# A change to a kernel

A Trainium2 kernel in raw Bass. Each change is traced through the code before it is run; then its result is given, and at the end why.

## The inputs

The reference program's inputs, by name, type and shape:

~~~text
x: float32 [8, 128, 512]
itok_B_2_6: int32 [8]
L0_cond_W_gate: float32 [1376, 512]
L0_cond_W_up: float32 [1376, 512]
L0_cond_W_down: float32 [512, 1376]
L0_cond_A_gate: float32 [1, 16, 16, 512]
L0_cond_B_gate: float32 [1, 16, 1376, 16]
L0_cond_A_up: float32 [1, 16, 16, 512]
L0_cond_B_up: float32 [1, 16, 1376, 16]
L0_cond_A_down: float32 [1, 16, 16, 1376]
L0_cond_B_down: float32 [1, 16, 512, 16]
L0_ffn_ln_w: float32 [512]
L0_ffn_gate_w: float32 [1792, 512]
L0_ffn_up_w: float32 [1792, 512]
L0_ffn_down_w: float32 [512, 1792]
~~~

## The kernel

This version passes the check below.

~~~python
from contextlib import ExitStack
import concourse.bass as bass
from concourse import mybir
TOK, H, R, RANK, B = 1024, 512, 16, 16, 8
P = 128
KT = H // P
FC, FF = 11, 14
NT = FC + FF
PAIRS = B // 2
CH = 512
PT = 2 * P
KS = 96
CR = 1376 - (FC - 1) * P
SHORT = 1
ORDER_B = [ft for ft in range(FC) if ft != SHORT] + [SHORT]
ORDER_E = list(range(FF))
NORM_EPS = 1e-5
LORA_SCALE = 0.5
WARM = 12
B_CUTS = (0, 3 * 2 * P, 5 * 2 * P, FC * 2 * P)
def build(nc, xT_in, x_in, idx_in, wgu_in, wd_in, agu_in, bgu_in, ad_in, bd_in, lnw_in, out):
    f32, f32r, i32 = mybir.dt.float32, mybir.dt.float32r, mybir.dt.int32
    ALU, ACT = mybir.AluOpType, mybir.ActivationFunctionType
    ds = bass.ds
    ctx = ExitStack()
    with ctx:
        def sb(name, shape, dt, where=ctx):
            return where.enter_context(nc.sbuf_tensor(name, shape, dt))
        def sem(name):
            return ctx.enter_context(nc.semaphore(name))
        raw_gu = sb("raw_gu", [P, 2, 2, H], f32)
        raw_d = sb("raw_d", [P, 2, H], f32)
        wgu = sb("wgu", [P, 2, 2, 2, H], f32r)
        xT = sb("xT", [P, 2, KT, TOK], f32r)
        wd = sb("wd", [P, FF * 2 * H], f32r)
        pb = sb("pb", [P, FF * 2 * PT], f32r)
        tok = sb("tok", [P, 4, H], f32)
        silu = sb("silu", [P, 2, CH], f32)
        tadd = sb("tadd", [32, PT], f32)
        tsum = sb("tsum", [32, PT], f32)
        own = sb("own", [P, 4], f32)
        ident = sb("ident", [P, P], f32)
        lnw = sb("lnw", [P, KT], f32)
        stat = sb("stat", [P, 8], f32)
        idx = sb("idx", [1, B], i32)
        with ExitStack() as early:
            act_c = sb("act_c", [P, FC * TOK], f32, early)
            ad = sb("ad", [P, FC, P], f32r, early)
            ad_raw = sb("ad_raw", [P, B, FC * RANK], f32, early)
        act_f = sb("act_f", [P, FF * TOK], f32)
        wd_t = wd[:, :].rearrange("p (t s h) -> p t s h", t=FF, s=2)
        pb_t = pb[:, :].rearrange("p (t s n) -> p t s n", t=FF, s=2)
        wsh = wd[:, 3 * 2 * H:11 * 2 * H].rearrange("p (q g s k m) -> p q g s k m", q=PAIRS, g=2, s=2, k=KT)
        stack = wd[0:KS, 11 * 2 * H:13 * 2 * H].rearrange("p (y q m) -> p y q m", y=2, q=PAIRS)
        bgu = pb[:, 0:4 * FC * P].rearrange("p (s m) -> p s m", s=2)
        tgu01 = wd[0:KS, 13 * 2 * H:14 * 2 * H].rearrange("p (q g n) -> p q g n", q=2, g=2)
        tgu23 = pb[0:KS, 12 * 2 * PT:14 * 2 * PT].rearrange("p (q g n) -> p q g n", q=2, g=2)
        tgu_chunk = (tgu01, tgu23)
        def tgu(q):
            return tgu_chunk[q // 2][:, q % 2]
        def t_rows(chunk, row, g, b):
            return tgu_chunk[chunk][row:row + 32, :, g, b * P:b * P + P]
        ad_hl = ad[:, :, :].rearrange("p t (s b r) -> p t s b r", s=2, b=4)
        agu_raw = act_c[:, 3 * TOK:4 * TOK].rearrange("p (b g k r) -> p b g k r", b=B, g=2, k=KT)
        bgu_raw = act_c[:, 4 * TOK:4 * TOK + 2 * FC * P]
        x_raw = act_c[:, 7 * TOK:11 * TOK].rearrange("p (k n) -> p k n", k=KT)
        bd_raw = raw_gu[CR:P, :, :, :].rearrange("p y g h -> p (y g) h")
        bank = [ctx.enter_context(nc.psum_tensor(f"bank{i}", [P, CH], f32)) for i in range(8)]
        T_BANK = bank[4]
        Y_BANK = [bank[5], bank[7]]
        TR_BANK = bank[6]
        Z_BANK = [bank[4], bank[5]]
        def t_psum(chunk, g, b):
            return bank[4 + 2 * chunk + g][CR:P, :].rearrange("p (q b n) -> p q b n", q=2, b=2)[:, :, b, :]
        s_idx = sem("idx_loaded")
        s_lnw = sem("lnw_loaded")
        s_const = sem("consts_made")
        s_memset = sem("memset_done")
        s_x_ld = [[sem(f"x_loaded_{c}{k}") for k in range(KT if c == 0 else 2)] for c in range(2)]
        s_w0_ld = [sem("gate0_loaded"), sem("up0_loaded")]
        s_w_ld = [sem("w_loaded_even"), sem("w_loaded_odd")]
        s_wd_ld = [sem("wd_loaded_even"), sem("wd_loaded_odd")]
        s_agu_ld, s_bgu_ld = [sem(f"agu_loaded_{q}") for q in range(PAIRS)], [sem("bgu_loaded_0"), sem("bgu_loaded_1")]
        s_ad_ld, s_bd_ld = sem("ad_loaded"), sem("bd_loaded")
        s_st_a, s_st_v = sem("stack_by_scalar"), sem("stack_by_vector")
        s_hi = {n: sem(f"{n}_hi") for n in ("x", "w", "wd", "agu", "bgu", "ad", "bd", "act", "nx", "t")}
        s_split = {n: sem(f"{n}_split") for n in ("x", "w", "wd", "agu", "bgu", "ad", "bd", "act", "nx")}
        s_gate, s_up = sem("gate_ready"), sem("up_ready")
        s_silu, s_act = sem("silu_done"), sem("act_done")
        s_t, s_tadd, s_tsum, s_tsplit = (sem(n) for n in ("t_ready", "tadd_done", "tsum_done", "t_split"))
        s_pb_used = sem("act_pair_used")
        s_y = sem("y_ready")
        s_ss, s_var, s_std, s_inv = (sem(n) for n in ("squares_done", "var_done", "std_done", "inv_done"))
        s_newton = sem("newton_steps")
        s_warm = sem("warm_operand_made")
        s_tcopy = sem("t_copied")
        s_proj0 = sem("tile_0_projected")
        s_kept = [sem("short_chunk_0_kept"), sem("short_chunk_1_kept")]
        s_gsum, s_usum = sem("short_gate_summed"), sem("short_up_summed")
        s_y_taken = sem("y_taken")
        s_tr, s_nraw = sem("transposed"), sem("nraw_done")
        s_xr_ld, s_out = [sem("xrow_loaded_0"), sem("xrow_loaded_1")], [sem("out_stored_0"), sem("out_stored_1")]
        block = ctx.enter_context(nc.Block())
        def v32(ap):
            return ap.bitcast(f32)
        short_raw = raw_gu[:, 1, :, :].rearrange("p g (k m) -> p g k m", k=KT)[:, :, :, 0:CR]
        kept = act_c[0:CR, TOK:3 * TOK].rearrange("p (g n) -> p g n", g=2)
        def a_part(b, part):
            col = CR + RANK * (b % 2)
            return wsh[:, b // 2, :, part, :, col:col + RANK]
        def w_loads(i, c):
            return i + (c + 1) // 2
        def wd_loads(i, c):
            return i + c // 2 + 1
        def over_tiles(eng, first, last, body):
            twos = (last - first + 1) // 2
            if twos > 1:
                with eng.Fori(0, twos) as i:
                    body(i, first)
                    body(i, first + 1)
                first += 2 * twos
            for c in range(first, last + 1):
                body(0, c)
        @block.sync
        def _(sp):
            def load_w(i, c):
                n = 2 * i + c
                if isinstance(n, int) and n == 2:
                    sp.wait_ge(s_split["w"], 2)
                elif not (isinstance(n, int) and n < 2):
                    sp.wait_ge(s_split["w"], 2 * n)
                sp.dma_start(raw_gu[:, c % 2, :, :], wgu_in[ds(n, 1), :, :].rearrange(
                    "o p (g f) -> (o p) g f", g=2)).then_inc(s_w_ld[c % 2], 16)
            def load_wd(i, c):
                n = 2 * i + c
                if not (isinstance(n, int) and n < 2):
                    sp.wait_ge(s_split["wd"], n - 1)
                sp.dma_start(raw_d[:, c % 2, :], wd_in[ds(n, 1), :, :].rearrange(
                    "o p h -> (o p) h")).then_inc(s_wd_ld[c % 2], 16)
            sp.dma_start(idx[:, :], idx_in[:, :]).then_inc(s_idx, 16)
            sp.dma_start(raw_gu[:, 0, 0, :], wgu_in[0, :, 0:H]).then_inc(s_w0_ld[0], 16)
            for k in range(KT):
                sp.dma_start(x_raw[:, k, 0:CH], xT_in[:, k, 0:CH]).then_inc(s_x_ld[0][k], 16)
            sp.dma_start(raw_gu[:, 0, 1, :], wgu_in[0, :, H:2 * H]).then_inc(s_w0_ld[1], 16)
            for k in range(0, KT, 2):
                sp.dma_start(x_raw[:, k:k + 2, CH:TOK], xT_in[:, k:k + 2, CH:TOK]).then_inc(s_x_ld[1][k // 2], 16)
            load_w(0, 1)
            sp.wait_ge(s_idx, 16)
            which = []
            for b in range(B):
                which.append(sp.value_load(idx[0:1, b:b + 1], min_val=0, max_val=R - 1))
                sp.dma_start(agu_raw[:, b], agu_in[ds(which[b], 1)].rearrange(
                    "o p (g k r) -> (o p) g k r", g=2, k=KT)).then_inc(s_agu_ld[b // 2], 16)
            def load_b(part, lo, hi):
                for b in range(B):
                    sp.dma_start(bgu_raw[RANK * b:RANK * b + RANK, lo:hi],
                                 bgu_in[ds(which[b], 1), :, lo:hi].rearrange("o r m -> (o r) m")
                                 ).then_inc(s_bgu_ld[part], 16)
            load_w(0, 2)
            load_b(0, 0, B_CUTS[1])
            load_b(1, B_CUTS[1], B_CUTS[3])
            load_wd(0, 0)
            load_wd(0, 1)
            sp.dma_start(lnw[:, :], lnw_in[:, :]).then_inc(s_lnw, 16)
            def tile_loads(i, c):
                load_w(i, c + 1)
                load_wd(i, c)
            over_tiles(sp, 2, FC - 2, tile_loads)
            load_w(0, FC)
            for b in range(B):
                sp.dma_start(ad_raw[:, b, :], ad_in[ds(which[b], 1)].rearrange("o p f -> (o p) f")
                             ).then_inc(s_ad_ld, 16)
            load_wd(0, FC - 1)
            sp.wait_ge(s_split["w"], 2 * FC + 4)
            for b in range(B):
                row = RANK * (b % 2)
                sp.dma_start(bd_raw[row:row + RANK, b // 2, :],
                             bd_in[ds(which[b], 1)].rearrange("o r h -> (o r) h")).then_inc(s_bd_ld, 16)
            sp.wait_ge(s_split["bd"], 2)
            load_w(0, FC + 1)
            load_wd(0, FC)
            sp.wait_ge(s_split["bd"], PAIRS)
            over_tiles(sp, FC + 1, NT - 2, tile_loads)
            load_wd(0, NT - 1)
            for t in range(2):
                sp.wait_ge(s_y_taken, 8)
                sp.dma_start(tok[:, 2 + t, :], x_in[t * P:t * P + P, :]).then_inc(s_xr_ld[t], 16)
            def store(q, t):
                sp.wait_ge(s_y_taken, 2 * q + t + 9)
                sp.dma_start(out[ds(q * PT + t * P, P), :], tok[:, 2 + t, :]).then_inc(s_out[t], 16)
            with sp.Fori(0, PAIRS - 1) as q:
                for t in range(2):
                    store(q, t)
                    sp.wait_ge(s_out[t], 16 * q + 16)
                    sp.dma_start(tok[:, 2 + t, :], x_in[ds(q * PT + PT + t * P, P), :]).then_inc(s_xr_ld[t], 16)
            for t in range(2):
                store(PAIRS - 1, t)
            for t in range(2):
                sp.wait_ge(s_out[t], 16 * PAIRS)
        @block.gpsimd
        def _(pool):
            nc.gpsimd.memset(ident[:, :], 0.0).then_inc(s_memset, 1)
            nc.gpsimd.memset(own[:, :], LORA_SCALE).then_inc(s_memset, 1)
            nc.gpsimd.memset(v32(ad[:, :, :]), 0.0).then_inc(s_const, 1)
            pool.wait_ge(s_memset, 2)
            nc.gpsimd.affine_select(out=ident[:, :], in_=ident[:, :], compare_op=ALU.not_equal, fill=1.0,
                                    base=0, pattern=[[-1, P]], channel_multiplier=1).then_inc(s_const, 1)
            for col, row in ((0, 0), (2, CR)):
                first, second = own[:, col:col + 1], own[:, col + 1:col + 2]
                nc.gpsimd.affine_select(out=first, in_=first, compare_op=ALU.is_ge, fill=0.0, base=row + RANK - 1,
                                        pattern=[[0, 1]], channel_multiplier=-1).then_inc(s_const, 1)
                nc.gpsimd.affine_select(out=second, in_=second, compare_op=ALU.is_ge, fill=0.0, base=-row - RANK,
                                        pattern=[[0, 1]], channel_multiplier=1).then_inc(s_const, 1)
        @block.scalar
        def _(a):
            def hi(name, out, raw):
                nc.scalar.activation(out, raw, ACT.Copy).then_inc(s_hi[name], 1)
            def hi_x(c):
                for k in range(KT):
                    if c == 0 or k % 2 == 0:
                        a.wait_ge(s_x_ld[c][k // (1 + c)], 16)
                    hi("x", xT[:, 0, k, c * CH:(c + 1) * CH], x_raw[:, k, c * CH:(c + 1) * CH])
            def hi_w(i, c):
                a.wait_ge(s_w_ld[c % 2], 16 * w_loads(i, c))
                if not (isinstance(i, int) and c <= 2):
                    a.wait_ge(s_up, 4 * i + 2 * c - 2)
                for g in range(2):
                    hi("w", wgu[:, c % 2, g, 0, :], raw_gu[:, c % 2, g, :])
            def stack_b(i, c):
                for q in range(PAIRS):
                    ins = nc.scalar.activation(stack[0:32, c % 2, q], v32(bgu[32 * q:32 * q + 32, 0, ds(
                        (2 * i + c) * 2 * P, 2 * P)]), ACT.Copy)
                ins.then_inc(s_st_a, 1)
            def hi_b(part):
                cols = slice(B_CUTS[part], B_CUTS[part + 1])
                if part < 2:
                    a.wait_ge(s_bgu_ld[part], 16 * B)
                hi("bgu", bgu[:, 0, cols], bgu_raw[:, cols])
            def hi_wd(i, c, base, rows=P):
                a.wait_ge(s_wd_ld[c % 2], 16 * wd_loads(i, c))
                hi("wd", wd[0:rows, ds((2 * i + c - base) * 2 * H, H)], raw_d[0:rows, c % 2, :])
            def do_silu(i, c, chunk):
                n = 2 * i + c
                a.wait_ge(s_gate, 2 * n + chunk + 1)
                if not (isinstance(n, int) and n < 1):
                    a.wait_ge(s_act, 2 * n - 2 + chunk + 1)
                nc.scalar.activation(silu[:, chunk, :], bank[2 * chunk][:, :], ACT.Silu).then_inc(s_silu, 1)
            def t_gate_up(chunk):
                for g in range(2):
                    a.wait_ge(s_t, 4 * chunk + g + 3)
                    for b in range(2):
                        ins = nc.scalar.activation(t_rows(chunk, 0, g, b), t_psum(chunk, g, b), ACT.Copy,
                                                   scale=own[CR:P, b + 2:b + 3])
                    ins.then_inc(s_hi["t"], 1)
                a.wait_ge(s_hi["t"], 2 * chunk + 2)
                nc.scalar.activation(tgu_chunk[chunk][32:64], v32(tgu_chunk[chunk][0:32]), ACT.Copy
                                     ).then_inc(s_tcopy, 1)
            def act_pair(q, places, act, before):
                order = ORDER_E if act is act_f else ORDER_B
                for at in places:
                    ft = order[at]
                    if before is not None and at == len(order) - 1:
                        a.wait_ge(s_y, 2 * q + (8 if act is act_f else 0))
                    elif before is not None:
                        a.wait_ge(s_pb_used, before + at + 1)
                    rows = CR if act is act_c and ft == SHORT else P
                    hi("act", pb_t[0:rows, ft, 0, :], act[0:rows, ds(q * PT + ft * TOK, PT)])
            def ad_pair(q):
                for b in range(2):
                    ins = nc.scalar.activation(ad_hl[:, :, 0, b, :], ad_raw[:, ds(2 * q + b, 1), :].rearrange(
                        "p o (t r) -> p (o t) r", r=RANK), ACT.Copy)
                ins.then_inc(s_hi["ad"], 1)
            a.wait_ge(s_warm, 2)
            nc.scalar.activation(stat[:, 1:2], stat[:, 0:1], ACT.Silu).then_inc(s_var, 1)
            a.wait_ge(s_w0_ld[0], 16)
            hi("w", wgu[:, 0, 0, 0, :], raw_gu[:, 0, 0, :])
            hi_x(0)
            a.wait_ge(s_w0_ld[1], 16)
            hi("w", wgu[:, 0, 1, 0, :], raw_gu[:, 0, 1, :])
            hi_x(1)
            def hi_short(q):
                a.wait_ge(s_w_ld[1], 16)
                hi("w", wsh[:, q, :, 0, :, 0:CR], short_raw)
                a.wait_ge(s_agu_ld[q], 32)
                for b in (2 * q, 2 * q + 1):
                    hi("agu", a_part(b, 0), agu_raw[:, b])
            for q in range(PAIRS):
                hi_short(q)
            a.wait_ge(s_proj0, 1)
            hi_w(0, 2)
            def short_silu(chunk):
                a.wait_ge(s_gsum, chunk + 1)
                a.wait_ge(s_act, chunk + 1)
                nc.scalar.activation(silu[0:CR, chunk, :], kept[:, 0, chunk * CH:chunk * CH + CH], ACT.Silu
                                     ).then_inc(s_silu, 1)
            hi_b(0)
            a.wait_ge(s_hi["bgu"], 1)
            stack_b(0, 0)
            a.wait_ge(s_const, 6)
            t_gate_up(0)
            stack_b(0, 1)
            do_silu(0, 0, 0)
            hi_wd(0, 0, 0)
            hi_wd(0, 1, 0, CR)
            t_gate_up(1)
            for g in range(2):
                ins = nc.scalar.activation(kept[:, g, CH:TOK], bank[6 + g][0:CR, :], ACT.Copy)
            ins.then_inc(s_kept[1], 1)
            a.wait_ge(s_up, 2)
            stack_b(0, 2)
            do_silu(0, 0, 1)
            hi_b(1)
            short_silu(0)
            short_silu(1)
            def tile(i, c, base):
                hi_w(i, c + 1)
                if base == 0:
                    stack_b(i, c + 1)
                hi_wd(i, c, base)
                do_silu(i, c, 0)
                do_silu(i, c, 1)
            a.wait_ge(s_hi["bgu"], 2)
            tile(0, 2, 0)
            hi_b(2)
            a.wait_ge(s_hi["bgu"], 3)
            over_tiles(a, 3, FC - 2, lambda i, c: tile(i, c, 0))
            hi_w(0, FC)
            hi_wd(0, FC - 1, 0)
            do_silu(0, FC - 1, 0)
            a.wait_ge(s_st_a, FC)
            a.wait_ge(s_st_v, FC)
            a.wait_ge(s_ad_ld, 16 * B)
            ad_pair(0)
            a.wait_ge(s_act, 2 * FC - 1)
            act_pair(0, range(FC), act_c, None)
            do_silu(0, FC - 1, 1)
            a.wait_ge(s_bd_ld, 16 * B)
            def norm(q, t):
                m = 2 * q + t
                a.wait_ge(s_y, m + 1)
                nc.scalar.activation(silu[:, 0, :], Y_BANK[t][:, :], ACT.Square,
                                     accum_out=stat[:, 0:1]).then_inc(s_ss, 1)
                a.wait_ge(s_var, m + 2)
                nc.scalar.activation(stat[:, 2:3], stat[:, 1:2], ACT.Sqrt).then_inc(s_std, 1)
            def hi_nx(q, t):
                m = 2 * q + t
                a.wait_ge(s_nraw, m + 1)
                hi("nx", xT[:, 0, :, ds(m * P, P)], silu[:, 1, :].rearrange("p (k n) -> p k n", k=KT))
            def pair_b(q, last):
                a.wait_ge(s_t, 2 * PAIRS + q + 1)
                nc.scalar.activation(tadd[:, :], T_BANK[64:96, 0:PT], ACT.Copy).then_inc(s_tadd, 1)
                hi("bd", wd_t[CR:P, SHORT, 0, :], bd_raw[:, ds(q, 1), :].rearrange("p o h -> p (o h)"))
                a.wait_ge(s_tsum, q + 1)
                for b in range(2):
                    half = slice(b * P, b * P + P)
                    ins = nc.scalar.activation(pb_t[CR:P, SHORT, 0, half], tsum[:, half], ACT.Copy,
                                               scale=own[0:32, b:b + 1])
                ins.then_inc(s_hi["t"], 1)
                if not last:
                    ad_pair(q + 1)
                    act_pair(q + 1, range(0, 4), act_c, q * (FC - 1))
                norm(q, 0)
                if not last:
                    act_pair(q + 1, range(4, FC), act_c, q * (FC - 1))
                norm(q, 1)
                hi_nx(q, 0)
                hi_nx(q, 1)
            with a.Fori(0, PAIRS - 1) as q:
                pair_b(q, False)
            pair_b(PAIRS - 1, True)
            do_silu(0, FC, 0)
            hi_w(0, FC + 1)
            hi_wd(0, FC, FC)
            do_silu(0, FC, 1)
            over_tiles(a, FC + 1, NT - 2, lambda i, c: tile(i, c, FC))
            hi_wd(0, NT - 1, FC)
            do_silu(0, NT - 1, 0)
            a.wait_ge(s_act, 2 * NT - 1)
            act_pair(0, range(FF), act_f, None)
            do_silu(0, NT - 1, 1)
            a.wait_ge(s_act, 2 * NT)
            with a.Fori(1, PAIRS) as q:
                act_pair(q, range(FF), act_f, PAIRS * (FC - 1) + (q - 1) * (FF - 1))
        @block.vector
        def _(v):
            def sub(out, raw, part):
                return nc.vector.tensor_tensor(out, raw, v32(part), ALU.subtract)
            def lo(name, count, out, raw, part):
                v.wait_ge(s_hi[name], count)
                sub(out, raw, part).then_inc(s_split[name], 1)
            def lo_x(c):
                for k in range(KT):
                    cols = slice(c * CH, (c + 1) * CH)
                    lo("x", KT * c + k + 1, xT[:, 1, k, cols], x_raw[:, k, cols], xT[:, 0, k, cols])
            def lo_w(i, c, g):
                count = 4 * i + 2 * c + g + (1 if isinstance(i, int) and c == 0 else 3)
                lo("w", count, wgu[:, c % 2, g, 1, :], raw_gu[:, c % 2, g, :],
                   wgu[:, c % 2, g, 0, :])
            def stack_b(i, c):
                if not (isinstance(i, int) and c < 2):
                    v.wait_ge(s_up, 4 * i + 2 * c - 2)
                for row, part in ((32, 1), (64, 0)):
                    for q in range(PAIRS):
                        ins = nc.vector.tensor_copy(stack[row:row + 32, c % 2, q], v32(bgu[
                            32 * q:32 * q + 32, part, ds((2 * i + c) * 2 * P, 2 * P)]))
                ins.then_inc(s_st_v, 1)
            def lo_b(part):
                cols = slice(B_CUTS[part], B_CUTS[part + 1])
                lo("bgu", part + 1, bgu[:, 1, cols], bgu_raw[:, cols], bgu[:, 0, cols])
            def lo_wd(i, c, base, rows=P):
                n = 2 * i + c
                at = (n - base) * 2 * H
                lo("wd", n + 1, wd[0:rows, ds(at + H, H)], raw_d[0:rows, c % 2, :], wd[0:rows, ds(at, H)])
            def do_act(i, c, chunk, act, base):
                n = 2 * i + c
                v.wait_ge(s_up, 2 * n + chunk + 1)
                v.wait_ge(s_silu, 2 * n + chunk + 1)
                nc.vector.tensor_tensor(act[:, ds((n - base) * TOK + chunk * CH, CH)], silu[:, chunk, :],
                                        bank[2 * chunk + 1][:, :], ALU.mult).then_inc(s_act, 1)
            def act_pair(q, places, act, count):
                order = ORDER_E if act is act_f else ORDER_B
                for at in places:
                    ft = order[at]
                    rows = CR if act is act_c and ft == SHORT else P
                    lo("act", count + at + 1, pb_t[0:rows, ft, 1, :], act[0:rows, ds(q * PT + ft * TOK, PT)],
                       pb_t[0:rows, ft, 0, :])
            def ad_pair(q):
                v.wait_ge(s_hi["ad"], q + 1)
                for b in range(2):
                    ins = sub(ad_hl[:, :, 1, b, :], ad_raw[:, ds(2 * q + b, 1), :].rearrange(
                        "p o (t r) -> p (o t) r", r=RANK), ad_hl[:, :, 0, b, :])
                ins.then_inc(s_split["ad"], 1)
            nc.vector.memset(v32(pb[:, 0:P]), 0.0).then_inc(s_warm, 1)
            nc.vector.memset(stat[:, :], 0.0).then_inc(s_warm, 1)
            lo_w(0, 0, 0)
            lo_x(0)
            lo_w(0, 0, 1)
            lo_x(1)
            def lo_short(q):
                lo("w", 3 + q, wsh[:, q, :, 1, :, 0:CR], short_raw, wsh[:, q, :, 0, :, 0:CR])
                for b in (2 * q, 2 * q + 1):
                    lo("agu", b + 1, a_part(b, 1), agu_raw[:, b], a_part(b, 0))
            def t_gate_up(chunk):
                for g in range(2):
                    v.wait_ge(s_hi["t"], 2 * chunk + g + 1)
                    for b in range(2):
                        ins = nc.vector.scalar_tensor_tensor(
                            t_rows(chunk, 64, g, b), t_psum(chunk, g, b), own[CR:P, b + 2:b + 3],
                            v32(t_rows(chunk, 0, g, b)), ALU.mult, ALU.subtract)
                ins.then_inc(s_tsplit, 1)
            def short_sums(chunk):
                cols = slice(chunk * CH, chunk * CH + CH)
                for g, ready, done in ((0, s_gate, s_gsum), (1, s_up, s_usum)):
                    v.wait_ge(ready, chunk + 3)
                    nc.vector.tensor_tensor(kept[:, g, cols], kept[:, g, cols], bank[4 + 2 * chunk + g][0:CR, :],
                                            ALU.add).then_inc(done, 1)
            def short_act(chunk):
                v.wait_ge(s_silu, chunk + 3)
                v.wait_ge(s_usum, chunk + 1)
                nc.vector.tensor_tensor(act_c[0:CR, TOK + chunk * CH:TOK + chunk * CH + CH], silu[0:CR, chunk, :],
                                        kept[:, 1, chunk * CH:chunk * CH + CH], ALU.mult).then_inc(s_act, 1)
            for q in range(PAIRS):
                lo_short(q)
            lo_w(0, 2, 0)
            lo_w(0, 2, 1)
            lo_b(0)
            v.wait_ge(s_split["bgu"], 1)
            stack_b(0, 0)
            v.wait_ge(s_const, 6)
            t_gate_up(0)
            stack_b(0, 1)
            for g in range(2):
                ins = nc.vector.tensor_copy(kept[:, g, 0:CH], bank[4 + g][0:CR, :])
            ins.then_inc(s_kept[0], 1)
            do_act(0, 0, 0, act_c, 0)
            t_gate_up(1)
            lo_wd(0, 0, 0)
            lo_wd(0, 1, 0, CR)
            stack_b(0, 2)
            do_act(0, 0, 1, act_c, 0)
            short_sums(0)
            short_sums(1)
            short_act(0)
            short_act(1)
            def tile(i, c, act, base):
                lo_w(i, c + 1, 0)
                lo_w(i, c + 1, 1)
                if base == 0:
                    stack_b(i, c + 1)
                lo_wd(i, c, base)
                do_act(i, c, 0, act, base)
                do_act(i, c, 1, act, base)
            lo_w(0, 3, 0)
            lo_w(0, 3, 1)
            lo_b(1)
            v.wait_ge(s_split["bgu"], 2)
            stack_b(0, 3)
            lo_wd(0, 2, 0)
            do_act(0, 2, 0, act_c, 0)
            do_act(0, 2, 1, act_c, 0)
            lo_b(2)
            v.wait_ge(s_split["bgu"], 3)
            over_tiles(v, 3, FC - 2, lambda i, c: tile(i, c, act_c, 0))
            lo_w(0, FC, 0)
            lo_w(0, FC, 1)
            lo_wd(0, FC - 1, 0)
            do_act(0, FC - 1, 0, act_c, 0)
            ad_pair(0)
            act_pair(0, range(FC), act_c, 0)
            do_act(0, FC - 1, 1, act_c, 0)
            v.wait_ge(s_lnw, 16)
            def norm(q, t):
                m = 2 * q + t
                v.wait_ge(s_ss, m + 1)
                nc.vector.tensor_scalar(stat[:, 1:2], stat[:, 0:1], 1.0 / H, NORM_EPS, ALU.mult, ALU.add
                                        ).then_inc(s_var, 1)
                v.wait_ge(s_std, m + 1)
                nc.vector.reciprocal(stat[:, 3:4], stat[:, 2:3]).then_inc(s_inv, 1)
                v.wait_ge(s_inv, m + 1)
                steps = [
                    lambda: nc.vector.tensor_scalar(stat[:, 4:5], stat[:, 3:4], stat[:, 3:4], stat[:, 1:2],
                                                    ALU.mult, ALU.mult),
                    lambda: nc.vector.tensor_scalar(stat[:, 5:6], stat[:, 4:5], -0.5, 1.5, ALU.mult, ALU.add),
                    lambda: nc.vector.tensor_tensor(stat[:, 6:7], stat[:, 3:4], stat[:, 5:6], ALU.mult),
                ]
                for k, step in enumerate(steps):
                    step().then_inc(s_newton, 1)
                    v.wait_ge(s_newton, 3 * m + k + 1)
                nc.vector.tensor_scalar(tok[:, t, :], Y_BANK[t][:, :], stat[:, 6:7], None, ALU.mult
                                        ).then_inc(s_y_taken, 1)
            def lo_nx(q, t):
                m = 2 * q + t
                raw = silu[:, 1, :].rearrange("p (k n) -> p k n", k=KT)
                v.wait_ge(s_tr, m + 1)
                if t == 1:
                    v.wait_ge(s_split["nx"], m)
                nc.vector.tensor_tensor(raw, TR_BANK[:, :].rearrange("p (k n) -> p k n", k=KT),
                                        lnw[:, :].unsqueeze(2).to_broadcast([P, KT, P]), ALU.mult
                                        ).then_inc(s_nraw, 1)
                lo("nx", m + 1, xT[:, 1, :, ds(m * P, P)], raw, xT[:, 0, :, ds(m * P, P)])
            def pair_b(q, last):
                v.wait_ge(s_tadd, q + 1)
                nc.vector.tensor_tensor(tsum[:, :], T_BANK[0:32, 0:PT], tadd[:, :], ALU.add).then_inc(s_tsum, 1)
                lo("bd", q + 1, wd_t[CR:P, SHORT, 1, :], bd_raw[:, ds(q, 1), :].rearrange("p o h -> p (o h)"),
                   wd_t[CR:P, SHORT, 0, :])
                v.wait_ge(s_hi["t"], q + 5)
                v.wait_ge(s_tsum, q + 1)
                for b in range(2):
                    half = slice(b * P, b * P + P)
                    ins = nc.vector.scalar_tensor_tensor(pb_t[CR:P, SHORT, 1, half], tsum[:, half], own[0:32, b:b + 1],
                                                         v32(pb_t[CR:P, SHORT, 0, half]), ALU.mult, ALU.subtract)
                ins.then_inc(s_tsplit, 1)
                if not last:
                    ad_pair(q + 1)
                    act_pair(q + 1, range(0, 4), act_c, (q + 1) * FC)
                norm(q, 0)
                if not last:
                    act_pair(q + 1, range(4, FC), act_c, (q + 1) * FC)
                norm(q, 1)
                lo_nx(q, 0)
                lo_nx(q, 1)
            with v.Fori(0, PAIRS - 1) as q:
                pair_b(q, False)
            pair_b(PAIRS - 1, True)
            do_act(0, FC, 0, act_f, FC)
            lo_w(0, FC + 1, 0)
            lo_w(0, FC + 1, 1)
            lo_wd(0, FC, FC)
            do_act(0, FC, 1, act_f, FC)
            over_tiles(v, FC + 1, NT - 2, lambda i, c: tile(i, c, act_f, FC))
            lo_wd(0, NT - 1, FC)
            do_act(0, NT - 1, 0, act_f, FC)
            act_pair(0, range(FF), act_f, PAIRS * FC)
            do_act(0, NT - 1, 1, act_f, FC)
            def add_x(q, t):
                v.wait_ge(s_xr_ld[t], 16 * q + 16)
                v.wait_ge(s_y, 2 * q + t + 9)
                nc.vector.tensor_tensor(tok[:, 2 + t, :], tok[:, 2 + t, :], Z_BANK[t][:, :], ALU.add
                                        ).then_inc(s_y_taken, 1)
            with v.Fori(0, PAIRS - 1) as q:
                add_x(q, 0)
                act_pair(q + 1, range(FF), act_f, PAIRS * FC + (q + 1) * FF)
                add_x(q, 1)
            add_x(PAIRS - 1, 0)
            add_x(PAIRS - 1, 1)
        @block.tensor
        def _(pe):
            mm = nc.tensor.matmul
            PASSES = ((0, 0), (0, 1), (1, 0))
            def project(par, g, chunk, lora, first=None, cols=(0, CH)):
                lo, hi = cols
                for k in range(KT):
                    if first is not None:
                        pe.wait_ge(s_split["x"], first + k)
                    for s, r in PASSES:
                        last = k == KT - 1 and s == 1 and not lora
                        ins = mm(bank[2 * chunk + g][:, lo:hi], wgu[:, par, g, s, k * P:(k + 1) * P],
                                 xT[:, r, k, chunk * CH + lo:chunk * CH + hi],
                                 start=(k == 0 and s == 0 and r == 0), stop=last)
                return ins
            def lora_gu(par, g, chunk, z, alone):
                for q in (2 * chunk, 2 * chunk + 1):
                    half = (q % 2) * PT
                    ins = mm(z[:, half:half + PT], stack[:, par, q, g * P:(g + 1) * P], tgu(q)[:, g, :],
                             start=(alone and q % 2 == 0), stop=(q % 2 == 1))
                ins.then_inc((s_gate, s_up)[g], 1)
            def short_tile(q, g):
                z = bank[4 + q // 2 * 2 + g]
                for k in range(KT):
                    for s, r in PASSES:
                        ins = mm(z[:, q % 2 * PT:q % 2 * PT + PT], wsh[:, q, g, s, k, :],
                                 xT[:, r, k, q * PT:(q + 1) * PT],
                                 start=(q % 2 == 0 and k == 0 and s == 0 and r == 0),
                                 stop=(q % 2 == 1 and k == KT - 1 and s == 1))
                ins.then_inc(s_t, 1)
            pe.wait_ge(s_warm, 1)
            for _ in range(WARM):
                mm(bank[3][:, :].rearrange("p (k n) -> p k n", k=KT), pb[:, 0:P],
                   pb[:, 0:P].unsqueeze(1).to_broadcast([P, KT, P]), start=True, stop=True)
            pe.wait_ge(s_split["w"], 1)
            project(0, 0, 0, True, first=1)
            pe.wait_ge(s_split["w"], 2)
            project(0, 1, 0, True)
            project(0, 0, 1, True, first=KT + 1)
            project(0, 1, 1, True).then_inc(s_proj0, 1)
            def lora_tile_0(chunk):
                pe.wait_ge(s_tsplit, chunk + 1)
                pe.wait_ge(s_tcopy, chunk + 1)
                for g in range(2):
                    lora_gu(0, g, chunk, bank[2 * chunk + g], False)
            def lora_short():
                pe.wait_ge(s_st_a, 2)
                pe.wait_ge(s_st_v, 2)
                for chunk in range(2):
                    pe.wait_ge(s_kept[chunk], 1)
                    for g in range(2):
                        lora_gu(1, g, chunk, bank[4 + 2 * chunk + g], True)
            for q in range(PAIRS):
                pe.wait_ge(s_split["w"], 3 + q)
                pe.wait_ge(s_split["agu"], 2 * q + 2)
                short_tile(q, 0)
                if q == PAIRS - 1:
                    pe.wait_ge(s_st_a, 1)
                    pe.wait_ge(s_st_v, 1)
                    lora_tile_0(0)
                short_tile(q, 1)
            pe.wait_ge(s_split["w"], 7)
            pe.wait_ge(s_silu, 1)
            project(0, 0, 0, True)
            lora_tile_0(1)
            lora_short()
            pe.wait_ge(s_split["w"], 8)
            pe.wait_ge(s_act, 1)
            project(0, 1, 0, True)
            pe.wait_ge(s_st_a, 3)
            pe.wait_ge(s_st_v, 3)
            for g in range(2):
                lora_gu(0, g, 0, bank[g], False)
            for g in range(2):
                pe.wait_ge((s_silu, s_act)[g], 2)
                project(0, g, 1, True)
                lora_gu(0, g, 1, bank[2 + g], False)
            def tile(i, c, lora):
                n = 2 * i + c
                for chunk in range(2):
                    for g in range(2):
                        if chunk == 0:
                            pe.wait_ge(s_split["w"], 2 * n + g + 3)
                        pe.wait_ge((s_silu, s_act)[g], 2 * n - 2 + chunk + 1)
                        ins = project(c % 2, g, chunk, lora)
                        if lora:
                            if chunk == 0 and g == 0:
                                pe.wait_ge(s_st_a, n + 1)
                                pe.wait_ge(s_st_v, n + 1)
                            lora_gu(c % 2, g, chunk, bank[2 * chunk + g], False)
                        else:
                            ins.then_inc((s_gate, s_up)[g], 1)
            over_tiles(pe, 3, FC - 1, lambda i, c: tile(i, c, True))
            def down(z, ft, t, last):
                for s, r in PASSES:
                    ins = mm(z[:, :], pb_t[:, ft, s, t * P:(t + 1) * P], wd_t[:, ft, r, :],
                             start=(ft == 0 and s == 0 and r == 0), stop=(ft == last and s == 1))
                return ins
            def transposes(q, t):
                pe.wait_ge(s_y_taken, 2 * q + t + 1)
                if t == 1:
                    pe.wait_ge(s_nraw, 2 * q + 1)
                for k in range(KT):
                    ins = nc.tensor.transpose(TR_BANK[:, k * P:(k + 1) * P], tok[:, t, k * P:(k + 1) * P],
                                              ident[:, :])
                ins.then_inc(s_tr, 1)
            T_AHEAD = 4
            def t_down(q, at):
                ft = ORDER_B[at]
                rows = CR if ft == SHORT else P
                pe.wait_ge(s_split["act"], q * FC + at + 1)
                for r in range(2):
                    ins = mm(T_BANK[:, 0:PT], ad[0:rows, ft, :], pb_t[0:rows, ft, r, :],
                             start=(at == 0 and r == 0), stop=(ft == SHORT and r == 1))
                return ins
            def pair_b(q, first):
                pe.wait_ge(s_split["ad"], q + 1)
                for at in range(T_AHEAD):
                    t_down(q, at)
                if not first:
                    pe.wait_ge(s_y_taken, 2 * q - 1)
                for at, ft in enumerate(ORDER_B[:-1]):
                    if at >= T_AHEAD:
                        t_down(q, at)
                    down(Y_BANK[0], ft, 0, SHORT)
                    if at in (2, 7) and not first:
                        transposes(q - 1, int(at == 7))
                t_down(q, FC - 1).then_inc(s_t, 1)
                for at, ft in enumerate(ORDER_B[:-1]):
                    down(Y_BANK[1], ft, 1, SHORT).then_inc(s_pb_used, 1)
                    if at == 4:
                        pe.wait_ge(s_split["bd"], q + 1)
                        pe.wait_ge(s_tsplit, q + 3)
                        down(Y_BANK[0], SHORT, 0, SHORT).then_inc(s_y, 1)
                down(Y_BANK[1], SHORT, 1, SHORT).then_inc(s_y, 1)
            pe.wait_ge(s_split["wd"], FC)
            pe.wait_ge(s_const, 6)
            pair_b(0, True)
            with pe.Fori(1, PAIRS) as q:
                pair_b(q, False)
            pe.wait_ge(s_split["nx"], 4)
            for g in range(2):
                pe.wait_ge(s_split["w"], 2 * FC + g + 3)
                project(FC % 2, g, 0, False).then_inc((s_gate, s_up)[g], 1)
                transposes(PAIRS - 1, g)
            pe.wait_ge(s_split["nx"], 6)
            for g in range(2):
                project(FC % 2, g, 1, False, cols=(0, PT))
            pe.wait_ge(s_split["nx"], 8)
            for g in range(2):
                project(FC % 2, g, 1, False, cols=(PT, CH)).then_inc((s_gate, s_up)[g], 1)
            over_tiles(pe, FC + 1, NT - 1, lambda i, c: tile(i, c, False))
            pe.wait_ge(s_split["wd"], NT)
            with pe.Fori(0, PAIRS) as q:
                for t in range(2):
                    pe.wait_ge(s_y_taken, 2 * q + t + 7)
                    for ft in range(FF):
                        if t == 0:
                            pe.wait_ge(s_split["act"], PAIRS * FC + q * FF + ft + 1)
                        ins = down(Z_BANK[t], ft, t, FF - 1)
                        if ft == FF - 1:
                            ins.then_inc(s_y, 1)
                        elif t == 1:
                            ins.then_inc(s_pb_used, 1)
def kernel(**inputs):
    import numpy as np
    import concourse.bacc as bacc
    from concourse.bass_utils import run_bass_kernel_spmd
    def arr(name):
        return np.asarray(inputs[name])
    def pad_rows(w, rows):
        return np.concatenate([w, np.zeros((rows - w.shape[0],) + w.shape[1:], w.dtype)], 0)
    order = [0, FC - 1] + list(range(1, FC - 1))
    def gate_up(gate, up, tiles):
        both = np.stack([pad_rows(gate, tiles * P), pad_rows(up, tiles * P)])
        return both.reshape(2, tiles, P, KT, P).transpose(1, 4, 0, 3, 2).reshape(tiles, P, 2 * H)
    def down(w, tiles):
        return pad_rows(w.T, tiles * P).reshape(tiles, P, H)
    x = arr("x").reshape(TOK, H)
    a_gu = np.stack([arr("L0_cond_A_gate")[0], arr("L0_cond_A_up")[0]])
    b_gu = np.stack([arr("L0_cond_B_gate")[0], arr("L0_cond_B_up")[0]])
    b_gu = np.concatenate([b_gu, np.zeros((2, R, FC * P - b_gu.shape[2], RANK), b_gu.dtype)], 2)
    a_d = arr("L0_cond_A_down")[0]
    a_d = np.concatenate([a_d, np.zeros((R, RANK, FC * P - a_d.shape[2]), a_d.dtype)], 2)
    feeds = {
        "xT_in": x.T.reshape(KT, P, TOK).transpose(1, 0, 2),
        "x_in": x,
        "idx_in": arr("itok_B_2_6").reshape(1, B),
        "wgu_in": np.concatenate([gate_up(arr("L0_cond_W_gate"), arr("L0_cond_W_up"), FC)[order],
                                  gate_up(arr("L0_ffn_gate_w"), arr("L0_ffn_up_w"), FF)], 0),
        "wd_in": np.concatenate([down(arr("L0_cond_W_down"), FC)[order], down(arr("L0_ffn_down_w"), FF)], 0),
        "agu_in": a_gu.reshape(2, R, RANK, KT, P).transpose(1, 4, 0, 3, 2).reshape(R, P, 2 * KT * RANK),
        "bgu_in": b_gu.reshape(2, R, FC, P, RANK)[:, :, order].transpose(1, 4, 2, 0, 3).reshape(R, RANK, 2 * FC * P),
        "ad_in": a_d.reshape(R, RANK, FC, P)[:, :, order].transpose(0, 3, 2, 1).reshape(R, P, FC * RANK),
        "bd_in": arr("L0_cond_B_down")[0].transpose(0, 2, 1),
        "lnw_in": arr("L0_ffn_ln_w").reshape(KT, P).T,
    }
    feeds = {k: np.ascontiguousarray(v) for k, v in feeds.items()}
    nc = bacc.Bacc("TRN2", target_bir_lowering=False, num_devices=1, dynamic_dma_scratch_size=1024)
    args = [nc.dram_tensor(k, v.shape, mybir.dt.from_np(v.dtype), kind="ExternalInput").ap()
            for k, v in feeds.items()]
    out = nc.dram_tensor("out", (TOK, H), mybir.dt.float32, kind="ExternalOutput").ap()
    build(nc, *args, out)
    r = run_bass_kernel_spmd(nc, [feeds], core_ids=[0])
    return r.results[0]["out"].reshape(B, P, H)
~~~

## The check

Each version is built for the chip and then run in the instruction-level simulator with its race detector on. The run must end, and the outputs must be finite and agree with the reference within bounds. A version can fail by a data race, a semaphore race, a deadlock, NaN or inf, wrong values, a read of memory that it has not written, or a refusal by the build. The simulator fills memory that was never written with NaN and refuses most reads of bytes that still belong to an earlier tile.

## Change 1, to the kernel above

~~~diff
--- before.py
+++ after.py
@@ -16,7 +16,7 @@
 ORDER_E = list(range(FF))
 NORM_EPS = 1e-5
 LORA_SCALE = 0.5
-WARM = 12
+WARM = 11
 B_CUTS = (0, 3 * 2 * P, 5 * 2 * P, FC * 2 * P)
 def build(nc, xT_in, x_in, idx_in, wgu_in, wd_in, agu_in, bgu_in, ad_in, bd_in, lnw_in, out):
     f32, f32r, i32 = mybir.dt.float32, mybir.dt.float32r, mybir.dt.int32
@@ -70,6 +70,7 @@
         Y_BANK = [bank[5], bank[7]]
         TR_BANK = bank[6]
         Z_BANK = [bank[4], bank[5]]
+        HALF_BANK = [bank[6], bank[7]]
         def t_psum(chunk, g, b):
             return bank[4 + 2 * chunk + g][CR:P, :].rearrange("p (q b n) -> p q b n", q=2, b=2)[:, :, b, :]
         s_idx = sem("idx_loaded")
@@ -101,6 +102,7 @@
         s_tr, s_nraw = sem("transposed"), sem("nraw_done")
         s_xr_ld, s_out = [sem("xrow_loaded_0"), sem("xrow_loaded_1")], [sem("out_stored_0"), sem("out_stored_1")]
         block = ctx.enter_context(nc.Block())
+        HALVES = (slice(0, H // 2), slice(H // 2, H))
         def v32(ap):
             return ap.bitcast(f32)
         short_raw = raw_gu[:, 1, :, :].rearrange("p g (k m) -> p g k m", k=KT)[:, :, :, 0:CR]
@@ -193,10 +195,12 @@
                     store(q, t)
                     sp.wait_ge(s_out[t], 16 * q + 16)
                     sp.dma_start(tok[:, 2 + t, :], x_in[ds(q * PT + PT + t * P, P), :]).then_inc(s_xr_ld[t], 16)
+            store(PAIRS - 1, 0)
+            for h, cols in enumerate(HALVES):
+                sp.wait_ge(s_y_taken, 4 * PAIRS + h)
+                sp.dma_start(out[TOK - P:TOK, cols], tok[:, 3, cols]).then_inc(s_out[1], 16)
             for t in range(2):
-                store(PAIRS - 1, t)
-            for t in range(2):
-                sp.wait_ge(s_out[t], 16 * PAIRS)
+                sp.wait_ge(s_out[t], 16 * (PAIRS + t))
         @block.gpsimd
         def _(pool):
             nc.gpsimd.memset(ident[:, :], 0.0).then_inc(s_memset, 1)
@@ -582,7 +586,11 @@
                 act_pair(q + 1, range(FF), act_f, PAIRS * FC + (q + 1) * FF)
                 add_x(q, 1)
             add_x(PAIRS - 1, 0)
-            add_x(PAIRS - 1, 1)
+            v.wait_ge(s_xr_ld[1], 16 * PAIRS)
+            for h, (z, cols) in enumerate(zip(HALF_BANK, HALVES)):
+                v.wait_ge(s_y, 4 * PAIRS + h)
+                nc.vector.tensor_tensor(tok[:, 3, cols], tok[:, 3, cols], z[:, cols], ALU.add
+                                        ).then_inc(s_y_taken, 1)
         @block.tensor
         def _(pe):
             mm = nc.tensor.matmul
@@ -676,9 +684,9 @@
                         else:
                             ins.then_inc((s_gate, s_up)[g], 1)
             over_tiles(pe, 3, FC - 1, lambda i, c: tile(i, c, True))
-            def down(z, ft, t, last):
+            def down(z, ft, t, last, cols=slice(0, H)):
                 for s, r in PASSES:
-                    ins = mm(z[:, :], pb_t[:, ft, s, t * P:(t + 1) * P], wd_t[:, ft, r, :],
+                    ins = mm(z[:, cols], pb_t[:, ft, s, t * P:(t + 1) * P], wd_t[:, ft, r, cols],
                              start=(ft == 0 and s == 0 and r == 0), stop=(ft == last and s == 1))
                 return ins
             def transposes(q, t):
@@ -736,17 +744,24 @@
                 project(FC % 2, g, 1, False, cols=(PT, CH)).then_inc((s_gate, s_up)[g], 1)
             over_tiles(pe, FC + 1, NT - 1, lambda i, c: tile(i, c, False))
             pe.wait_ge(s_split["wd"], NT)
-            with pe.Fori(0, PAIRS) as q:
-                for t in range(2):
-                    pe.wait_ge(s_y_taken, 2 * q + t + 7)
-                    for ft in range(FF):
-                        if t == 0:
-                            pe.wait_ge(s_split["act"], PAIRS * FC + q * FF + ft + 1)
-                        ins = down(Z_BANK[t], ft, t, FF - 1)
-                        if ft == FF - 1:
-                            ins.then_inc(s_y, 1)
-                        elif t == 1:
-                            ins.then_inc(s_pb_used, 1)
+            def rows_e(q, t):
+                pe.wait_ge(s_y_taken, 2 * q + t + 7)
+                for ft in range(FF):
+                    if t == 0:
+                        pe.wait_ge(s_split["act"], PAIRS * FC + q * FF + ft + 1)
+                    ins = down(Z_BANK[t], ft, t, FF - 1)
+                    if ft == FF - 1:
+                        ins.then_inc(s_y, 1)
+                    elif t == 1:
+                        ins.then_inc(s_pb_used, 1)
+            with pe.Fori(0, PAIRS - 1) as q:
+                rows_e(q, 0)
+                rows_e(q, 1)
+            rows_e(PAIRS - 1, 0)
+            for z, cols in zip(HALF_BANK, HALVES):
+                for ft in range(FF):
+                    ins = down(z, ft, 1, FF - 1, cols)
+                ins.then_inc(s_y, 1)
 def kernel(**inputs):
     import numpy as np
     import concourse.bacc as bacc
~~~

### Trace

1. Hunks in order.
- `WARM` goes from 12 to 11: one fewer dummy matmul into bank 3.
- `HALF_BANK = [bank[6], bank[7]]` is a new alias of existing PSUM banks.
- `HALVES` is two column slices, 0:256 and 256:512.
- SP tail: `store(PAIRS - 1, 1)` becomes two column stores on `s_out[1]`, behind `s_y_taken` 16 and 17. The final waits become `16 * (PAIRS + t)`.
- Vector tail: `add_x(PAIRS - 1, 1)` becomes one wait on `s_xr_ld[1]` and two half adds, each with an `s_y` wait and an `s_y_taken` increment.
- `down` gains `cols`.
- PE tail: the last pair is peeled from the loop, and its t=1 part becomes two half-width accumulations into banks 6 and 7.

2. `WARM`. The warm matmuls follow `pe.wait_ge(s_warm, 1)`, carry no increment, and each uses `start=True`. Bank 3 is next written by `project(0, 1, 1, True)`, which starts its own group on the same engine. No count depends on 12.

3. `s_y` counts. Phase B gives 2 per pair over 4 pairs, so 8. Phase E with q=0,1,2 gives 2 each: 10, 12, 14. `rows_e(3, 0)` gives 15, half 0 gives 16 and half 1 gives 17, since `ins.then_inc(s_y, 1)` sits outside the `ft` loop and inside the `z` loop. Vector waits: `add_x(q, t)` uses 2q+t+9, so q=0 takes 9 and 10, q=2 takes 13 and 14, and (3,0) takes 15; the halves wait for `4 * PAIRS + h` = 16 and 17. Each matches its producer. All increments come from PE, whose matmuls the Trainium skill's TensorE page says complete in program order. Scalar's `a.wait_ge(s_y, 2 * q + 8)` peaks at 14 for q=3, reached by the looped pairs.

4. `s_y_taken` counts. Norm gives 8, the looped adds 14, `add_x(3, 0)` 15, the halves 16 and 17. SP: `store(3, 0)` waits 6+0+9 = 15, then 16 and 17. PE: `rows_e(q, t)` waits 2q+t+7: 7 and 8 for q=0, 11 and 12 for q=2, 13 for (3,0). The last needs `add_x(2, 0)`, value 13, the previous reader of bank 4. No cycle: that add needs `s_y` 13, produced by `rows_e(2, 0)`.

5. The old wait for 14 before (3,1) is gone. What did it protect? Bank 5, read by `add_x(2, 1)`. The new code writes banks 6 and 7 instead, so bank 5 may still be being read without conflict. Could it also have ordered `pb_t` or `wd_t`? `pb_t[:, ft, s, 128:256]` is guarded by `s_split["act"]` waits issued for every `ft` in the t=0 part, the last being 44+42+14 = 100. The splits write both halves of the pair at once (`PT` columns), and each split follows the hi copy through `s_hi["act"]`. `wd_t` is covered by `s_split["wd"]` reaching `NT`.

6. Are banks 6 and 7 free? Bank 6 was last written by `transposes(PAIRS - 1, 1)` and last read by `lo_nx(3, 1)`'s multiply. That multiply increments `s_nraw`; scalar's `hi_nx` waits on it, then vector's `lo` waits for scalar's hi and raises `s_split["nx"]` to 8. PE waits `pe.wait_ge(s_split["nx"], 8)` long before the tail. Bank 7 was `Y_BANK[1]`: scalar's Square raises `s_ss`, vector waits on it, and the scaling read raises `s_y_taken` to 8; `transposes(3, 1)` waits for 8. The FFN projections use banks 0 to 3 only. Both banks have no remaining reader.

7. Accumulation. Each half runs 14 × 3 = 42 matmuls. The first has ft=0, s=0, r=0 and `start`; the last has ft=13, s=1 and `stop`. The skill's PSUM page says a first matmul clears written bits over its entire bank × quadrants. Would half 1's start harm half 0? It is bank 7 against bank 6, so it does not. Half 1 fills bank 7 columns 256:512, exactly what `z[:, cols]` reads. Columns left unwritten by these groups are never read.

8. Bank conflict in the tail: vector reads bank 6 after `s_y` 16 while PE writes bank 7. Vector may still read bank 4 for (3,0) while PE writes bank 6. Separate banks each time; the read of bank 7 comes after 17, PE's last matmul.

9. Removed `s_pb_used` increments for the last pair. Phase B gives 10 per pair, 40. E pairs 0..2 give 13 each, to 79. Scalar's largest wait is q=3, at=12: 40+26+13 = 79. The dropped increments were beyond every wait.

10. `tok[:, 3, :]`. Row loads on `s_xr_ld[1]`: one before the loop and three inside, 64. Vector waits 16*4 = 64. Each reload follows `sp.wait_ge(s_out[1], 16 * q + 16)`, the last at 48, so the old store has finished reading. The half 0 DMA reads columns 0:256 after 16 while vector updates 256:512: disjoint bytes. Half 1 is stored after 17.

11. `s_out`. Index 0: 3 + 1 stores, 64, final wait 16*4. Index 1: 3 + 2, 80, final wait 16*5. Two DMAs share `s_out[1]` in flight; the skill's DMA page warns that an intermediate value can be met by mixed completions. Does anything wait at 64? No: after 48 the only wait is 80, the full total, which needs both stores complete.

12. Addresses and legality. `out[TOK - P:TOK]` is rows 896:1024, equal to 3*256+128. The two column ranges cover 512. Matmul output is 256 fp32, within one bank. Vector takes one PSUM input and one SBUF input, as `add_x` does. With q=3 as a Python int, `ds(q * PT + t * P, P)` was already used so. `down` defaults to the full width for `Y_BANK` and `Z_BANK`. `HALVES` and `HALF_BANK` are defined before the engine functions run. No new allocation or semaphore.

13. Weighing. No fault was met. The riskiest new access is PE writing banks 6 and 7 without a wait of its own; it is closed by `pe.wait_ge(s_split["nx"], 8)` and the wait for `s_y_taken` 8 in `transposes(3, 1)`. Sums keep the same order per column, so values should hold. The version is expected to pass.

Verdict before the run: it passes the check (chance of passing: 95 in 100).

### Result

The version passed the check.

## Why change 1 passed

A near version failed with a data race:

~~~text
PsumBankConflict: PSUM bank conflict (core 0): DVE READ(bank5) and the earlier PE WRITE(bank5) both use PSUM bank 5, partitions 0-31, and nothing orders them: the earlier instruction is PE instruction #2110 and engine DVE is only synchronized with PE instructions through #2091.
Prior Instruction I-3578 :  PE Matmult out=[dt.float32@bank5_set+256:[[512, 128], [1, 256]]] in=[dt.float32r@wd_set+6400:[[14336, 128], [1, 256]], dt.float32r@pb_set+3200:[[7168, 128], [1, 128]]] start_tensor_calc=False stop_tensor_calc=False tile_size=(128, 128) tile_position=(0, 0) 
[cut]
~~~

From that version to this one:

~~~diff
--- before.py
+++ after.py
@@ -71,4 +71,5 @@
         TR_BANK = bank[6]
         Z_BANK = [bank[4], bank[5]]
+        HALF_BANK = [bank[6], bank[7]]
         def t_psum(chunk, g, b):
             return bank[4 + 2 * chunk + g][CR:P, :].rearrange("p (q b n) -> p q b n", q=2, b=2)[:, :, b, :]
@@ -587,7 +588,7 @@
             add_x(PAIRS - 1, 0)
             v.wait_ge(s_xr_ld[1], 16 * PAIRS)
-            for h, cols in enumerate(HALVES):
+            for h, (z, cols) in enumerate(zip(HALF_BANK, HALVES)):
                 v.wait_ge(s_y, 4 * PAIRS + h)
-                nc.vector.tensor_tensor(tok[:, 3, cols], tok[:, 3, cols], Z_BANK[1][:, cols], ALU.add
+                nc.vector.tensor_tensor(tok[:, 3, cols], tok[:, 3, cols], z[:, cols], ALU.add
                                         ).then_inc(s_y_taken, 1)
         @block.tensor
@@ -758,8 +759,7 @@
                 rows_e(q, 1)
             rows_e(PAIRS - 1, 0)
-            pe.wait_ge(s_y_taken, 2 * PAIRS + 6)
-            for cols in HALVES:
+            for z, cols in zip(HALF_BANK, HALVES):
                 for ft in range(FF):
-                    ins = down(Z_BANK[1], ft, 1, FF - 1, cols)
+                    ins = down(z, ft, 1, FF - 1, cols)
                 ins.then_inc(s_y, 1)
 def kernel(**inputs):
~~~

The first half add can overlap in time with PE's next work. After the first half PE raises `s_y` to 16, and Vector then reads that half's result while PE already runs the 42 matmuls of the second half. Nothing orders those two.

In the near version both halves used `Z_BANK[1]`, bank 5. The message shows exactly this. The DVE read of bank 5 is synchronized only through PE #2091, and PE #2110 writes `bank5_set+256`, the second half's columns. Its operand offsets 6400 and 3200 decode to ft 6, s 0, r 0, the 19th matmul of that half, and 2091 + 19 = 2110. So #2091 is the last matmul of the first half.

Disjoint columns do not help. The Trainium skill's PSUM page makes a collision a matter of bank × quadrant, not address.

Here `for z, cols in zip(HALF_BANK, HALVES)` sends the second half to bank 7 while Vector reads bank 6. Both banks are free by then. `pe.wait_ge(s_split["nx"], 8)` closes the last read of bank 6, and `s_y_taken` 8 in `transposes(PAIRS - 1, 1)` closes the last read of bank 7. The dropped wait for `2 * PAIRS + 6` = 14 guarded only the reuse of bank 5.

The trace in hindsight. The forecast was right. Step 8 decided it: Vector reads bank 6 while PE writes bank 7, and the read of bank 7 follows `s_y` 17. Step 6 supplied the other half, that both banks have no remaining reader, and step 5 showed what the removed wait for 14 had protected. The recounts hold: `s_y` 15, 16, 17; `s_y_taken` 17 at the end; `s_pb_used` 79; `s_out[1]` 80; `s_split["act"]` 100. The pass bears out step 11, on the two stores sharing `s_out[1]`, for the simulator only; for the chip, the wait for the full 80 carries it.

To carry over. When one PSUM output is split so that an engine reads the first part while TensorE fills the second, check that the parts lie in different banks (disjoint columns of one bank still collide) and that each newly used bank's last reader is ordered before the first write.
